# A change to a kernel

A Trainium2 kernel in raw Bass. Each change is traced through the code before it is run; then its result is given, and at the end why.

## The inputs

From the reference program:

~~~python
kernel_name = 'mk_adaln_d2_jaxref_r8_4f40ed'
~~~

The reference program's inputs, by name, type and shape:

~~~text
L0_attn_x: float32 [16, 512, 128]
L0_attn_w_attn: float32 [128, 384]
L0_attn_w_proj: float32 [128, 128]
L0_ffn_W_r: float32 [128, 128]
L0_ffn_W_k: float32 [128, 128]
L0_ffn_W_v: float32 [128, 128]
L0_ffn_mu_r: float32 [128]
L0_ffn_mu_k: float32 [128]
L0_c: float32 [16, 128]
L0_wmod: float32 [128, 768]
L1_attn_Wq: float32 [128, 128]
L1_attn_Wk: float32 [128, 128]
L1_attn_Wv: float32 [128, 128]
L1_attn_Wg: float32 [128, 128]
L1_attn_Wo: float32 [128, 128]
L1_attn_gn_w: float32 [128]
L1_attn_gn_b: float32 [128]
L1_ffn_Wqkv: float32 [384, 128]
L1_ffn_bqkv: float32 [384]
L1_ffn_Wo: float32 [128, 128]
L1_ffn_bo: float32 [128]
L1_ffn_g1: float32 [128]
L1_ffn_be1: float32 [128]
L1_ffn_g2: float32 [128]
L1_ffn_be2: float32 [128]
L1_ffn_Wg: float32 [8, 128]
L1_ffn_W1: float32 [8, 128, 512]
L1_ffn_b1: float32 [8, 512]
L1_ffn_W2: float32 [8, 512, 128]
L1_ffn_b2: float32 [8, 128]
L1_c: float32 [16, 128]
L1_wmod: float32 [128, 768]
~~~

## The kernel

This version passes the check below. Parts that the changes do not touch are left out, as marked.

~~~python
from contextlib import ExitStack
import concourse.bass as bass
from concourse import mybir
F32 = mybir.dt.float32
I32 = mybir.dt.int32
U32 = mybir.dt.uint32
ALU = mybir.AluOpType
ACT = mybir.ActivationFunctionType
AX = mybir.AxisListType
B, T, C = 16, 512, 128
P = 128
TPB = T // P
NT = B * TPB
H, D = 16, 8
# ... lines 15 to 18 left out
E, DF = 8, 512
FC = DF // P
SLOTS = 71
CAP = B * T + P
# ... lines 23 to 30 left out
def wait(e, sem, value):
    if isinstance(value, int) and value <= 0:
        return
    e.wait_ge(sem, value)
def prologue(nc, A, K):
    with ExitStack() as ctx:
# ... lines 37 to 64 left out
        def diagonals(e, g, done):
            if g >= 2:
                e.wait_ge(wg_ps, g - 1)
            e.tensor_tensor(diag[:, g % 2, :, :], K.ident[:, :].unsqueeze(1).to_broadcast([P, 4, P]),
                            gates[:, g // 4, 4 * (g % 4):4 * (g % 4) + 4].unsqueeze(2).to_broadcast([P, 4, P]),
                            ALU.mult).then_inc(done, 1)
        with nc.Block() as block:
            @block.sync
            def _(sp):
                sp.dma_start(craw[0:16, :], A["L0_c"]).then_inc(s_c, 16)
                sp.dma_start(craw[16:32, :], A["L1_c"]).then_inc(s_c, 16)
                sp.dma_start(K.ident[:, :], A["k_ident"]).then_inc(ident_in, 16)
# ... lines 77 to 85 left out
            def _(act):
# ... lines 87 to 96 left out
                act.dma_start(K.blk[:, :, :], A["k_blk"].rearrange("p (h j) -> p h j", h=H)).then_inc(s_tab, 16)
# ... lines 98 to 102 left out
                for g in range(3):
                    n = min(4, 11 - 4 * g)
                    act.wait_ge(wt_ps, g + 1)
                    act.activation(K.W[:, 4 * g:4 * g + n, :].rearrange("p a b -> p (a b)"), ps[2 + g][:, 0:n * P],
                                   ACT.Copy).then_inc(wt_done, 1)
                act.wait_ge(wt_ps, 4)
                act.activation(K.wg8[:, :], ps[5][:, 0:E], ACT.Copy).then_inc(wt_done, 1)
                for g in range(12):
                    act.wait_ge(wg_ps, g + 1)
                    act.activation(K.wgate[:, g // 4, 4 * (g % 4):4 * (g % 4) + 4, :].rearrange("p a b -> p (a b)"),
                                   ps[6 + g % 2][:, :], ACT.Copy).then_inc(wg_done, 1)
            @block.tensor
            def _(pe):
                pe.wait_ge(s_c, 32)
                pe.wait_ge(ident_in, 16)
                pe.transpose(ps[0][:, 0:32], craw[:, :], K.ident[0:32, 0:32]).then_inc(csT, 1)
# ... lines 119 to 129 left out
                for i in range(11):
# ... lines 131 to 133 left out
                    else:
                        mm = pe.transpose(o, raw[:, i, :], K.ident[:, :])
                    if i % 4 == 3 or i == 10:
                        mm.then_inc(wt_ps, 1)
                pe.transpose(ps[5][:, 0:E], raw8[:, :], K.ident[0:E, 0:E]).then_inc(wt_ps, 1)
# ... lines 139 to 162 left out
            def _(v):
# ... lines 164 to 199 left out
                for n in range(48, NT):
# ... lines 201 to 203 left out
def finish_stats_vector(v, K, var_ready, std_ready, rstd_ready, part=0, n=slice(0, NT)):
# ... lines 205 to 219 left out
def finish_stats_scalar(act, K, var_ready, std_ready, rstd_ready, part=0, n=slice(0, NT)):
# ... lines 221 to 223 left out
def tile_stats(v, K, x, n, done):
    v.bn_stats(K.bn[:, ds(n, 1), :].rearrange("p a f -> p (a f)"), x[:, ds(n, 1), :].rearrange("p a f -> p (a f)"))\
     .then_inc(done, 1)
def attention(nc, A, K, layer):
    J = 9 if layer == 0 else 8
    SC = D * J
    NP = NT // 2
    heads = [(0, 6), (6, 11), (11, 16)]
    sh, scl = (SA0, CA0) if layer == 0 else (SA1, CA1)
    K.cleared = sorted(nc.released_uncleared_semaphores)
    with ExitStack() as ctx:
        sb = lambda n, s, d=F32: ctx.enter_context(nc.sbuf_tensor(f"a{layer}_{n}", s, d))
        sem = lambda n: ctx.enter_context(nc.semaphore(f"a{layer}_{n}"))
        pb = lambda n: ctx.enter_context(nc.psum_tensor(f"a{layer}_{n}", [P, 512], F32))
        pS = [pb(f"pS{c}") for c in range(3)]
        pR, pT, pQ, pI, pO = pb("pR"), pb("pT"), pb("pQ"), pb("pI"), pb("pO")
        xn = sb("xn", [P, TPB, P])
        hT = sb("hT", [P, TPB * P])
        qk = sb("qk", [P, 2, TPB, P])
        vv = sb("vv", [P, TPB, H, J])
        kv = sb("kv", [P, TPB, H, J, D])
        tt = sb("tt", [P, TPB, H, J, D + 1])
        R = sb("R", [P, H, J])
        qT = sb("qT", [P, P])
        nd = sb("nd", [P, 2, H, J])
        rec = pO[:, 256:256 + 2 * H]
        y = sb("y", [P, 2, P])
        yT = sb("yT", [P, 2, P])
        if layer == 0:
            ea = sb("ea", [P, 2, 2 * P])
            eb = sb("eb", [P, 2, 2 * P])
            den = pO[:, 256 + 2 * H:256 + 4 * H]
            wqkv = K.wqkv0[:, :]
        else:
            ra = sb("ra", [P, 2, 2 * P])
            rb = sb("rb", [P, 2, 2 * P])
            gate = [K.wgate[:, 0, 4 * s:4 * s + 4, :].rearrange("p a f -> p (a f)") for s in range(3)]
            sq = sb("sq", [P, 2, P])
            vs = sb("vs", [P, 2 * H])
            sd = sb("sd", [P, 2 * H])
            yaff = sb("yaff", [P, 2 * P])
            wqkv = K.W[:, W_Q1:W_V1 + 1, :].rearrange("p a b -> p (a b)")
        var_ready, std_ready, rstd_ready = sem("var"), sem("std"), sem("rstd")
        half_done, tab_in = sem("half_done"), sem("tab_in")
        xn_ready, xn_T, hT_ready = sem("xn_ready"), sem("xn_T"), sem("hT_ready")
        qkv_ps, v_ready, e_ready, qk_ready = sem("qkv_ps"), sem("v_ready"), sem("e_ready"), sem("qk_ready")
        ones_set, relu_done = sem("ones_set"), sem("relu_done")
        gate_ps, gate_ready, rope_read, rope_b = sem("gate_ps"), sem("gate_ready"), sem("rope_read"), sem("rope_b")
        kv_ready, u_done, t_done, red_done = sem("kv_ready"), sem("u_done"), sem("t_done"), sem("red_done")
        p_done, r_ready, q_T, qT_ready = sem("p_done"), sem("r_ready"), sem("q_T"), sem("qT_ready")
        inter_ps, inter_ready = sem("inter_ps"), sem("inter_ready")
        den_done, rec_done, y_ready, y_T, yT_ready = (sem("den_done"), sem("rec_done"), sem("y_ready"),
                                                      sem("y_T"), sem("yT_ready"))
# ... lines 277 to 284 stand in the diff
            return t[:, ds(n, 1), :].rearrange("p a f -> p (a f)")
        def column(t, n):
            return t[:, ds(n, 1)]
        def pair(b, u, d):
            if isinstance(b, int) and not 0 <= 2 * b + u + d < NP:
                return None
            return b + (u + d) // 2, (u + d) % 2
        def known(b, d):
            return not isinstance(b, int) or b + d < B
        def qk_count(b, t):
            return 4 * b + t + 1 if layer == 0 else 2 * b + t // 2 + 1
        def act_normalise(act, b, t):
            wait(act, xn_T, 4 * b - 3 + t)
            act.activation(xn[:, t, :], tile(K.X, 4 * b + t), ACT.Identity, bias=column(K.nmr, 4 * b + t),
                           scale=column(K.rstd, 4 * b + t)).then_inc(xn_ready, 1)
        def pe_transpose_x(pe, b):
            for t in range(TPB):
                pe.wait_ge(xn_ready, 4 * b + t + 1)
                if t == 0:
                    wait(pe, hT_ready if layer == 0 else gate_ready, b)
                pe.transpose(pT[:, t * P:(t + 1) * P], xn[:, t, :], K.ident[:, :]).then_inc(xn_T, 1)
        def act_modulate(act, b):
            act.wait_ge(xn_T, 4 * b + 4)
            wait(act, qkv_ps, 4 * b)
            if layer == 1:
                wait(act, gate_ps, b)
            act.activation(hT[:, :], pT[:, :], ACT.Identity, bias=column(K.mod[:, sh, :], b),
                           scale=column(K.mod[:, scl, :], b)).then_inc(hT_ready, 1)
        def bank_of(b, t, start):
            return (pQ, pO, pI, pR)[t] if start else pQ
        def pe_qkv(pe, b, t, start=False):
            m = 4 * b + t
            pe.wait_ge(hT_ready, b + 1)
# ... lines 318 to 324 stand in the diff
            pQ = bank_of(b, t, start)
            act.wait_ge(qkv_ps, m + 1)
            wait(act, kv_ready, 2 * b - 2 + t // 2 + 1)
            if t < 3:
                wait(act, p_done, 3 * b - 3 + t + 1)
            act.activation(vv[:, t, :, 0:D], pQ[:, 2 * P:3 * P].rearrange("p (h j) -> p h j", h=H),
                           ACT.Copy).then_inc(v_ready, 1)
            if layer == 0:
                wait(act, e_ready, m - 1)
                act.activation(ea[:, t % 2, :], pQ[:, 0:2 * P], ACT.Relu, scale=-1.0).then_inc(relu_done, 1)
                act.wait_ge(relu_done, m + 1)
                wait(act, qk_ready, m - 1)
                act.activation(eb[:, t % 2, :], ea[:, t % 2, :], ACT.Exp, scale=-1.0).then_inc(e_ready, 1)
        def slot_free(e, b, t):
            wait(e, kv_ready, 2 * b - 2 + t // 2 + 1)
            wait(e, t_done, 3 * (4 * b + t - 3))
            wait(e, p_done, 3 * b - 3 + min(t + 1, 3))
            if t > 0:
                wait(e, q_T, 3 * b - 3 + t)
        def vec_qk(v, b, t, start=False):
            m = 4 * b + t
            pQ = bank_of(b, t, start)
            if layer == 0:
                v.wait_ge(e_ready, m + 1)
                v.wait_ge(v_ready, m + 1)
                slot_free(v, b, t)
                two = lambda a: a.rearrange("p (a f) -> p a f", a=2)
                v.scalar_tensor_tensor(out=qk[:, :, t, :], in0=two(pQ[:, 0:2 * P]), scalar=1.0,
                                       in1=two(eb[:, t % 2, :]), op0=ALU.add, op1=ALU.max).then_inc(qk_ready, 1)
            else:
                v.wait_ge(v_ready, m + 1)
                wait(v, qk_ready, 2 * b + t // 2)
                v.tensor_tensor(ra[:, t % 2, :], pQ[:, 0:2 * P], K.rope_c[:, t, :], ALU.mult).then_inc(rope_b, 1)
                pv = pQ[:, 0:2 * P].rearrange("p (g u i) -> p g u i", u=2, i=D // 2)
                rv = rb[:, t % 2, :].rearrange("p (g u i) -> p g u i", u=2, i=D // 2)
                sv = K.rope_s[:, t, :].rearrange("p (g u i) -> p g u i", u=2, i=D // 2)
                v.tensor_tensor(rv[:, :, 0, :], pv[:, :, 1, :], sv[:, :, 0, :], ALU.mult).then_inc(rope_b, 1)
                v.tensor_tensor(rv[:, :, 1, :], pv[:, :, 0, :], sv[:, :, 1, :], ALU.mult).then_inc(rope_read, 1)
        def pool_rope(pool, b, u):
# ... lines 364 to 366 left out
            slot_free(pool, b, t + 1)
            four = lambda r: r[:, :, :].rearrange("p t (a f) -> p a t f", a=2)
            pool.tensor_tensor(qk[:, :, t:t + 2, :], four(ra), four(rb), ALU.add).then_inc(qk_ready, 1)
        def pool_kv(pool, b, u):
            n, t = 2 * b + u, 2 * u
            pool.wait_ge(qk_ready, qk_count(b, t + 1))
            pool.wait_ge(v_ready, 4 * b + t + 2)
            wait(pool, u_done, 6 * (n - 1))
            kk = qk[:, 1, t:t + 2, :].rearrange("p t (h i) -> p (t h) i", h=H)
            rows = vv[:, t:t + 2, :, :].rearrange("p t h j -> p (t h) j")
            pool.tensor_tensor(kv[:, t:t + 2, :, :, :].rearrange("p t h j i -> p (t h) j i"),
                               kk.unsqueeze(2).to_broadcast([P, 2 * H, J, D]),
                               rows.unsqueeze(3).to_broadcast([P, 2 * H, J, D]), ALU.mult).then_inc(kv_ready, 1)
        def pe_states(pe, b, t):
            n = 4 * b + t
            pe.wait_ge(kv_ready, 2 * b + t // 2 + 1)
            flat = kv[:, t, :, :, :].rearrange("p h j i -> p (h j i)")
            for c, (h0, h1) in enumerate(heads):
# ... lines 385 to 394 stand in the diff
            wait(pe, r_ready, 3 * b + t)
            pe.wait_ge(v_ready, 4 * b + t + 1)
# ... lines 397 to 421 stand in the diff
                mm = pe.matmul(pO[:, k * P:(k + 1) * P], yT[:, k, :], tile(K.wgate[:, 0 if layer == 0 else 2, :, :], b),
                               start=True, stop=True)
            mm.then_inc(proj_ps, 1)
        def act_inter(act, b, t):
            n = 4 * b + t
            act.wait_ge(inter_ps, 3 * b + t)
            wait(act, red_done, n - 3)
            act.activation(tt[:, t, :, :, D], pI[:, 0:H * J].rearrange("p (h j) -> p h j", h=H),
# ... lines 430 to 446 stand in the diff
        def pool_gate(pool, b, u, slot):
            n = 2 * b + u
            pool.wait_ge(aff_done, n + 1)
            pool.wait_ge(gate_ready, b + 1)
            wait(pool, proj_ps, n)
            pool.tensor_tensor(yT[:, :, :].rearrange("p a f -> p (a f)"), yaff[:, :],
                               gate[slot][:, 2 * u * P:2 * (u + 1) * P], ALU.mult).then_inc(yT_ready, 1)
        def vec_product(v, b, t, c):
            n = 4 * b + t
            h0, h1 = heads[c]
            q = qk[:, 0, t, :].rearrange("p (h i) -> p h i", h=H)
            wait(v, red_done, n - 3)
            v.wait_ge(u_done, 3 * n + c + 1)
            v.tensor_tensor(tt[:, t, h0:h1, :, 0:D],
                            pS[c][:, 0:(h1 - h0) * SC].rearrange("p (h j i) -> p h j i", i=D, j=J),
                            q[:, h0:h1, :].unsqueeze(2).to_broadcast([P, h1 - h0, J, D]),
                            ALU.mult).then_inc(t_done, 1)
        def vec_state(v, b, t):
            v.wait_ge(p_done, 3 * b + t + 1)
            wait(v, inter_ps, 3 * b + t)
            v.tensor_tensor(R[:, :, :], pR[:, 0:H * J].rearrange("p (h j) -> p h j", h=H), K.blk[:, :, 0:J],
# ... lines 468 to 473 left out
        def vec_sum(v, b, t):
# ... lines 475 to 478 left out
            if t > 0:
                v.wait_ge(inter_ready, 3 * b + t)
                rows = D + 1
            wait(v, y_ready, 2 * b + t // 2)
# ... lines 483 to 496 left out
            act.wait_ge(var_done, n + 1)
            wait(act, rec_done, n)
            act.activation(sd[:, :], vs[:, :], ACT.Sqrt, bias=K.eps[:, 0:1], scale=1.0 / D).then_inc(sd_done, 1)
        def vec_var(v, b, u):
            n = 2 * b + u
            v.wait_ge(sq_done, n + 1)
            wait(v, sd_done, n)
            v.tensor_reduce(vs[:, :], sq[:, :, :].rearrange("p t (h j) -> p (t h) j", h=H), AX.X, ALU.add)\
             .then_inc(var_done, 1)
        def vec_rec(v, b, u):
            n = 2 * b + u
            wait(v, y_ready, n)
            if layer == 0:
                v.wait_ge(den_done, n + 1)
                v.reciprocal(rec, den).then_inc(rec_done, 1)
            else:
                v.wait_ge(sd_done, n + 1)
                v.reciprocal(rec, sd[:, :]).then_inc(rec_done, 1)
# ... lines 515 to 521 stand in the diff
        def vec_residual(v, b, u):
            n = 2 * b + u
            v.wait_ge(proj_ps, n + 1)
            wait(v, x_done, n)
            x = K.X[:, ds(4 * b + 2 * u, 2), :].rearrange("p a f -> p (a f)")
            v.tensor_tensor(x, pO[:, 0:2 * P], x, ALU.add).then_inc(x_done, 1)
        def vec_stats(v, b, u, k):
            v.wait_ge(x_done, 2 * b + u + 1)
            tile_stats(v, K, K.X, 4 * b + 2 * u + k, bn_done)
        def act_gate(act, b, slot):
            act.wait_ge(gate_ps, b + 1)
            wait(act, yT_ready, 2 * b - 4)
            act.activation(gate[slot], pT[:, :], ACT.Silu).then_inc(gate_ready, 1)
            act.preload_act_table_set("sqrt_and_others")
        def pe_gate(pe, b):
            pe.wait_ge(hT_ready, b + 1)
            pe.matmul(pT[:, :], K.W[:, W_G1, :], hT[:, :], start=True, stop=True).then_inc(gate_ps, 1)
# ... lines 539 to 569 stand in the diff
            if cur:
                if u == 0 and known(b, 1):
# ... lines 572 to 599 stand in the diff
            late = last and known(last[0], 1) and (last[0] + 1, 2 * last[1] + 1)
            if cur:
                vec_product(v, b, ta, 0)
            if layer == 0 and done:
                vec_stats(v, *done, 0)
            if layer == 1 and late:
                vec_qk(v, *late)
            if cur:
# ... lines 608 to 638 stand in the diff
                    vec_state(v, b, tb)
            if last:
                if layer == 1:
# ... lines 642 to 656 stand in the diff
                pe_transpose_x(pe, 0)
                for t in range(TPB):
                    pe_qkv(pe, 0, t, start=True)
                if layer == 1:
                    pe_gate(pe, 0)
                pe_states(pe, 0, 0)
                pe_transpose_x(pe, 1)
                pe.wait_ge(v_ready, 4)
                pe.wait_ge(qk_free, 4)
                for b in range(2):
                    for u in range(2):
                        pe_step(pe, b, u, first=(b == 0 and u == 0))
                with pe.Fori(2, B - 2) as b:
                    pe_step(pe, b, 0)
                    pe_step(pe, b, 1)
                for b in range(B - 2, B + 2):
                    for u in range(2):
                        pe_step(pe, b, u)
            @block.scalar
            def _(act):
                finish_stats_scalar(act, K, var_ready, std_ready, rstd_ready)
                act.wait_ge(ones_set, 1)
                for t in range(TPB):
                    act_normalise(act, 0, t)
                act_modulate(act, 0)
                for t in range(TPB):
                    act_qkv(act, 0, t, start=True)
                for t in range(TPB):
                    act_normalise(act, 1, t)
                if layer == 1:
                    act_gate(act, 0, 0)
# ... lines 688 to 690 left out
                if layer == 0:
                    with act.Fori(2, B - 2) as b:
                        act_step(act, b, 0, 0)
                        act_step(act, b, 1, 0)
                else:
                    with act.Fori(0, (B - 4) // 3) as i:
# ... lines 697 to 699 left out
                for b in range(B - 2, B + 1):
                    for u in range(2):
                        act_step(act, b, u, b, more=False)
                if layer == 1:
                    finish_stats_scalar(act, K, var_ready, std_ready, rstd_ready, 1, slice(0, 8))
            @block.vector
            def _(v):
                v.memset(vv[:, :, :, :], 1.0).then_inc(ones_set, 1)
                finish_stats_vector(v, K, var_ready, std_ready, rstd_ready)
                for t in range(TPB):
                    vec_qk(v, 0, t, start=True)
# ... lines 711 to 713 left out
                with v.Fori(2, B - 1) as b:
                    vec_step(v, b, 0)
                    vec_step(v, b, 1)
                for b in range(B - 1, B + 2):
# ... lines 718 to 720 left out
                if layer == 1:
# ... lines 722 to 724 left out
                    v.wait_ge(bn_done, 8)
                    finish_stats_vector(v, K, var_ready, std_ready, rstd_ready, 1, slice(0, 8))
            @block.gpsimd
            def _(pool):
                if layer == 1:
                    clear_semaphores(pool, K.cleared)
                    pool.tensor_tensor(K.gw[:, :], K.rows[:, 2, :], K.tab[:, 2, :], ALU.mult).then_inc(gw_ready, 1)
                    pool_rope(pool, 0, 0)
                pool_kv(pool, 0, 0)
                for b in range(2):
                    for u in range(2):
                        pool_step(pool, b, u, b)
                if layer == 0:
                    with pool.Fori(2, B - 2) as b:
                        pool_step(pool, b, 0, 0)
                        pool_step(pool, b, 1, 0)
                else:
                    with pool.Fori(0, (B - 4) // 3) as i:
# ... lines 743 to 749 stand in the diff
            def _(sp):
                if layer == 0:
                    row = lambda v: v.rearrange("(a n) -> a n", a=1)
                    sp.dma_start(K.rope_c[:, :, :], A["k_rope_c"].rearrange("(t p) n -> p t n", p=P)).then_inc(tab_in, 16)
                    sp.dma_start(K.rope_s[:, :, :], A["k_rope_s"].rearrange("(t p) n -> p t n", p=P)).then_inc(tab_in, 16)
                    sp.dma_start(K.mask[:, :], A["k_mask"]).then_inc(tab_in, 16)
                    for i, v in enumerate(("g1", "be1", "g2", "be2")):
                        sp.dma_start(K.rows[:, i, :], row(A["L1_ffn_" + v]).to_broadcast([P, P])).then_inc(tab_in, 16)
                    sp.dma_start(K.w1[:, :, 0:DF], A["L1_ffn_W1"].rearrange("e d f -> d e f")).then_inc(tab_in, 16)
                    sp.dma_start(K.w2[:, :, :, :], A["L1_ffn_W2"].rearrange("e (c p) f -> p e c f", p=P)).then_inc(tab_in, 16)
                    sp.dma_start(K.w1[:, :, DF + FC:], A["L1_ffn_b2"].rearrange("(a e) f -> a e f", a=1)
                                 .to_broadcast([P, E, P])).then_inc(tab_in, 16)
                    sp.wait_ge(tab_in, 10 * 16)
                if layer == 1:
                    by_batch = A["xs"].rearrange("(t p b) f -> b p t f", p=P, t=TPB)
                    by_group = A["xs"].rearrange("(g n p) f -> g p n f", p=P, n=4)
                    with sp.Fori(0, B - 1) as b:
                        sp.wait_ge(x_done, 2 * b + 2)
                        sp.dma_start(by_batch[ds(b, 1), :, :, :].rearrange("o p t f -> (o p) t f"),
                                     K.X[:, ds(4 * b, 4), :]).then_inc(x_out, 16)
                    for t in range(TPB):
                        sp.wait_ge(x_done, 2 * (B - 1) + t // 2 + 1)
                        sp.dma_start(by_batch[B - 1, :, t, :], K.X[:, 4 * (B - 1) + t, :]).then_inc(x_out, 16)
                        if t == 0:
                            sp.wait_ge(x_out, 16 * B)
                            for g in range(4):
                                sp.dma_start(K.X[:, 4 * g:4 * g + 4, :], by_group[g]).then_inc(x_back, 16)
                    sp.wait_ge(x_out, 16 * (B + 3))
                    sp.wait_ge(x_back, 4 * 16)
                    sp.wait_ge(gw_ready, 1)
def token_shift_ffn(nc, A, K):
    with ExitStack() as ctx:
        sb = lambda n, s, d=F32: ctx.enter_context(nc.sbuf_tensor(f"f_{n}", s, d))
        sem = lambda n: ctx.enter_context(nc.semaphore(f"f_{n}"))
        pb = lambda n: [ctx.enter_context(nc.psum_tensor(f"f_{n}{i}", [P, 512], F32)) for i in range(2)]
# ... lines 785 to 803 left out
        def act_normalise(act, b):
            for t in range(TPB):
                wait(act, xn_T, 4 * b - 3 + t)
                act.activation(xn[:, t, :], K.X[:, ds(4 * b + t, 1), :].rearrange("p a f -> p (a f)"), ACT.Identity,
                               bias=K.nmr[:, ds(4 * b + t, 1)], scale=K.rstd[:, ds(4 * b + t, 1)]).then_inc(xn_ready, 1)
# ... lines 809 to 813 left out
        def pe_h(pe, b, p):
            for t in range(TPB):
# ... lines 816 to 818 left out
                pe.transpose(pT[p][:, t * P:(t + 1) * P], xn[:, t, :], K.ident[:, :]).then_inc(xn_T, 1)
# ... lines 820 to 873 left out
        def vec_stats(v, b):
            for t in range(TPB):
                tile_stats(v, K, K.X, 4 * b + t, bn_done)
        def vec_residual(v, b, p):
            v.wait_ge(vm_ready, b + 1)
            x = K.X[:, ds(4 * b, 4), :].rearrange("p a f -> p (a f)")
            v.tensor_tensor(x, pV[p][:, :], x, ALU.add).then_inc(x_done, 1)
        def pe_rows(pe):
            pe.wait_ge(prep_set, 2)
            for e in range(E):
                at = 32 * (e % 4)
                pe.matmul(pV[e // 4][at:at + 32, :], be1[:, 0:32], K.w1[:, e, 0:DF], start=True, stop=True,
                               skip_group_check=True)
            pe.transpose(cols_ps[0][:, 0:P], K.bo[:, :], K.ident[:, :]).then_inc(rows_ps, 1)
# ... lines 888 to 892 left out
        def pe_columns(pe):
            pe.wait_ge(rows_ready, 3)
            for k in range(2):
                for c in range(FC):
                    pe.transpose(cols_ps[k][:, c * P:(c + 1) * P], b1_rows[:, k, c * P:(c + 1) * P], K.ident[:, :])
            pe.wait_ge(prep_in, 2 * 16)
            pe.transpose(b1_ps, b1_raw[:, :], K.ident[0:E * FC, 0:E * FC])
            pe.matmul(wgc_ps, mean[:, :], wg1[:, :], start=True, stop=True)
            pe.matmul(c8_ps, be1[:, :], K.wg8[:, :], start=True, stop=True)
            pe.transpose(wo_ps, K.W[:, W_FO, :], K.ident[:, :])
# ... lines 903 to 928 left out
        def there(b):
            return not isinstance(b, int) or 0 <= b < B
        def pe_step(pe, s, p):
# ... lines 932 to 937 left out
            if isinstance(s, int) and s == 1:
                pe.wait_ge(router_done, 3)
        def act_step(act, s, p):
# ... lines 941 to 946 left out
            if there(s + 3):
                act_normalise(act, s + 3)
        def vec_step(v, s, p):
# ... lines 950 to 953 left out
            if there(s - 2):
                vec_stats(v, s - 2)
            if there(s - 1):
                vec_residual(v, s - 1, 1 - p)
# ... lines 958 to 962 left out
        def run(e, step, between=None):
# ... lines 964 to 967 left out
            with e.Fori(1, B // 2 - 2) as i:
                step(e, 2 * i, 0)
                step(e, 2 * i + 1, 1)
            for s in range(B - 4, B + 1):
                step(e, s, s % 2)
        with nc.Block() as block:
# ... lines 974 to 981 left out
            def _(act):
                finish_stats_scalar(act, K, var_ready, std_ready, rstd_ready)
                act_normalise(act, 0)
                act_h(act, 0, 0)
                act_normalise(act, 1)
                act_h(act, 1, 1)
                act_normalise(act, 2)
                run(act, act_step)
            @block.vector
            def _(v):
# ... lines 992 to 997 left out
                v.wait_ge(x_done, B)
                vec_stats(v, B - 1)
# ... lines 1000 to 1015 left out
def attend_and_route(nc, A, K, slot_row, expert):
    G = NT // 4
    left = sorted(set(nc.released_uncleared_semaphores) - set(K.cleared))
    UG, RG, VG = 7, 6, 5
    with ExitStack() as ctx:
        sb = lambda n, s, d=F32: ctx.enter_context(nc.sbuf_tensor(f"m_{n}", s, d))
        sem = lambda n: ctx.enter_context(nc.semaphore(f"m_{n}"))
        pb = lambda n: ctx.enter_context(nc.psum_tensor(f"m_{n}", [P, 512], F32))
        pT, pq, pk, pS, pO = (pb(n) for n in ("pT", "pq", "pk", "pS", "pO"))
        rows_ps = ctx.enter_context(nc.psum_tensor("m_rows_ps", [P, 3 * 512], F32))
        four = lambda at: rows_ps[:, at:at + 4 * PE_].rearrange("p (t f) -> p t f", f=PE_)
        pv, pU = four(512 - 3 * PE_), four(1024 - PE_)
        pos, sums = rows_ps[:, 0:8 * E].rearrange("p (e n) -> p e n", e=E), rows_ps[:, 8 * E:9 * E]
        rc, lg, first = pS[:, 0:16], pS[:, 64:64 + 8 * E].rearrange("p (n e) -> p n e", e=E), pS[:, 128:136]
# ... lines 1030 to 1035 left out
        hT, qT = sb("hT", [P, 4 * P]), sb("qT", [P, 2, 4 * P])
# ... lines 1037 to 1047 left out
        q_ready, kc_ready, v_ready = sem("q_ready"), sem("kc_ready"), sem("v_ready")
# ... lines 1049 to 1053 left out
        before, ones, steps = (sb(n, [P, P]) for n in ("before", "ones", "steps"))
        tie, caps, ids = sb("tie", [P, E]), sb("caps", [P, E]), sb("ids", [P, NT])
# ... lines 1056 to 1080 left out
        pair = lambda r: span(r, RG)
# ... lines 1082 to 1125 left out
        def pe_T(pe, g):
            pe.wait_ge(h_ready, g + 1)
            wait(pe, hT_ready, g)
            for t in range(4):
                mm = pe.transpose(pT[:, t * P:(t + 1) * P], U[:, 4 * (g % UG) + t, :], K.ident[:, :])
            mm.then_inc(h_T, 1)
        def act_hT(act, g):
            act.wait_ge(h_T, g + 1)
            wait(act, v_ps, g)
            act.activation(hT[:, :], pT[:, :], ACT.Copy).then_inc(hT_ready, 1)
# ... lines 1136 to 1141 left out
        def pe_v(pe, g):
# ... lines 1143 to 1145 left out
            wait(pe, v_ready, g)
# ... lines 1147 to 1149 left out
        def act_q(act, g):
            act.wait_ge(q_ps, g + 1)
            wait(act, s_ps, g - 1)
            act.activation(qT[:, g % 2, :], pq[:, :], ACT.Identity, bias=K.cols[:, BQ:BQ + 1]).then_inc(q_ready, 1)
# ... lines 1154 to 1164 left out
        def act_v(act, g):
# ... lines 1166 to 1168 left out
            act.activation(v_[:, g % VG, :, :], pv, ACT.Copy).then_inc(v_ready, 1)
        def pe_scores(pe, g):
# ... lines 1171 to 1178 left out
            for t in range(4):
                for c in range(4):
                    at = t * P + 32 * c
                    mm = pe.matmul(pS[32 * c:32 * c + 32, t * P:(t + 1) * P].rearrange("p (h s) -> p h s", h=FH),
                                   qT[:, g % 2, at:at + 32], kx[:, g % 2, :, at:at + 32], start=False, stop=True,
# ... lines 1184 to 1224 left out
        def pe_values(pe, g):
            pe.wait_ge(ax_in[g % 2], 64 * (g // 2 + 1))
            pe.wait_ge(v_ready, g + 1)
            wait(pe, oT_ready, g)
            for t in range(4):
                for hd in range(FH):
                    at = t * P + 32 * hd
                    mm = pe.matmul(pO[32 * hd:32 * hd + 32, t * P:(t + 1) * P].rearrange("p (c s) -> p c s", c=4),
                                   v_[:, g % VG, t, 32 * hd:32 * hd + 32], ax[:, g % 2, :, at:at + 32],
# ... lines 1234 to 1239 left out
        def pe_out(pe, g):
            pe.wait_ge(oT_ready, g + 1)
            pe.wait_ge(v_ready, min(g + 4, G))
# ... lines 1243 to 1253 left out
        def vec_logits(v, g):
            v.wait_ge(w_ps, g + 1)
            v.wait_ge(v_ready, g + 1)
# ... lines 1257 to 1259 left out
        def vec_stats(v, g):
            v.wait_ge(u_ready, g + 1)
            wait(v, var_done, 4 * g)
            for t in range(4):
                v.bn_stats(ubn[:, t, :], S[:, 4 * (g % RG) + t, 0:P]).then_inc(bn_done, 1)
# ... lines 1265 to 1270 left out
        def act_places(act, g):
# ... lines 1272 to 1275 left out
            act.activation(S[:, ring(g), TO], ids[:, 4 * g:4 * g + 4], ACT.Copy).then_inc(place_done, 1)
        def act_rstd(act, r):
# ... lines 1278 to 1282 left out
            act.activation(S[:, pair(r), RS], uln[:, 0:n], ACT.Exp, scale=-0.5).then_inc(rstd_done, 1)
        def vec_choose(v, link, r):
# ... lines 1285 to 1293 left out
            v.scalar_tensor_tensor(out=S[:, pair(r), MR], in0=umv[:, half(r), 0], scalar=-1.0, in1=S[:, pair(r), RS],
                                   op0=ALU.mult, op1=ALU.mult).then_inc(mr_done, 1)
            link(v.tensor_tensor(lgn, raw[:, half(r), :], by_e(S[:, pair(r), RS], n), ALU.mult))
# ... lines 1297 to 1300 left out
            link(v.tensor_reduce(first[:, 0:n], lgn, AX.X, ALU.max))
            link(v.tensor_tensor(mine, ties, by_e(first[:, 0:n], n), ALU.is_equal))
# ... lines 1303 to 1312 left out
        def vec_dest(v, link, r):
            n, at = tiles(r), 4 * (groups(r)[0] % 2)
# ... lines 1315 to 1323 left out
            v.tensor_copy(dest[:, groups(r)[0] // 2 % 2, at:at + n], posf[:, 0:n]).then_inc(dest_ready, 1)
            if r < G // 2:
                link(v.tensor_copy(hot[:, :, 0], upto[:, :, 8]))
        def write_pad(q, e):
            at = q.value_load(pad_at[0:1, e:e + 1], min_val=0, max_val=E * CAP - P)
            q.dma_start(A["ys"][ds(at, P), :], pad).then_inc(pads_out, 16)
        def pool_row(pool, g, t):
# ... lines 1331 to 1338 left out
            at = 4 * (g % 2) + t
            pool.indirect_dma_start(out=A["ys"], out_offset=bass.IndirectOffsetOnAxis(ap=dest[:, g // 2 % 2, at:at + 1], axis=0),
# ... lines 1341 to 1362 left out
        def act_step(act, s):
# ... lines 1364 to 1390 left out
            if 0 <= s - RG < SLOTS - NT:
                at = E * CAP + P * (s - RG)
                act.dma_start(A["ys"][at:at + P, :], A["k_pad"]).then_inc(pads_out, 16)
# ... lines 1394 to 1399 left out
        def vec_step(v, s, link):
            if there(s - 2):
                vec_u(v, s - 2)
                vec_logits(v, s - 2)
                vec_stats(v, s - 2)
# ... lines 1405 to 1460 left out
        def run(e, step, before={}):
# ... lines 1462 to 1465 left out
        with nc.Block() as block:
            @block.sync
            def _(sp):
# ... lines 1469 to 1492 left out
                sp.wait_ge(pads_out, 16 * (E + SLOTS - NT))
# ... lines 1494 to 1507 left out
            def _(v):
# ... lines 1509 to 1519 left out
                def after_step(k):
# ... lines 1521 to 1524 left out
                    v.memset(pad[:, TO:TO + 1], float(B * T)).then_inc(pads_ready, 1)
# ... lines 1526 to 1554 left out
def run_experts(nc, A, K, slot_row, expert, out):
    ROWS = 20
    with ExitStack() as ctx:
        sb = lambda n, s, d=F32: ctx.enter_context(nc.sbuf_tensor(f"x_{n}", s, d))
        sem = lambda n: ctx.enter_context(nc.semaphore(f"x_{n}"))
        pb = lambda n: ctx.enter_context(nc.psum_tensor(f"x_{n}", [P, 512], F32))
# ... lines 1561 to 1563 left out
        yT, w1, hT = sb("yT", [P, 2, P]), sb("w1", [P, 4, DF + FC + P]), sb("hT", [P, 2, DF])
# ... lines 1565 to 1569 left out
        y_T, yT_ready, w1_ready, h_ps, h_act, h_vec, z_ps = (
            sem(n) for n in ("y_T", "yT_ready", "w1_ready", "h_ps", "h_act", "h_vec", "z_ps"))
# ... lines 1572 to 1579 left out
        def sp_rows(sp, j):
            at = sp.value_load(slot_row[0:1, j:j + 1], min_val=0, max_val=E * CAP + P * (SLOTS - NT - 1))
# ... lines 1582 to 1585 left out
            sp.dma_start(yl[:, j % ROWS, :], A["ys"][ds(at, P), :]).then_inc(y_in[j % ROWS], 16)
        def act_yn(act, j):
            y_arrived(act, j)
            wait(act, y_T, j - 5)
# ... lines 1590 to 1593 left out
        def pe_T(pe, j):
            pe.wait_ge(yn_ready, j + 1)
            wait(pe, yT_ready, j - 1)
            pe.transpose(pT[j % 2][:, 0:P], yn[:, j % 6, :], K.ident[:, :]).then_inc(y_T, 1)
        def act_yT(act, j):
            act.wait_ge(y_T, j + 1)
            wait(act, h_ps, j - 1)
            act.activation(yT[:, j % 2, :], pT[j % 2][:, 0:P], ACT.Copy).then_inc(yT_ready, 1)
        def act_w1(act, j):
# ... lines 1603 to 1606 left out
            act.activation(w1[:, j % 4, :], K.w1[:, ds(e, 1), :].rearrange("p a f -> p (a f)"), ACT.Copy)\
# ... lines 1608 to 1616 left out
        def pe_h(pe, j):
            pe.wait_ge(yT_ready, j + 1)
# ... lines 1619 to 1621 left out
            for c in range(FC):
                p = (pA, pB)[c // 2][j % 2][:, (c % 2) * P:(c % 2 + 1) * P]
                mm = pe.matmul(p, w1[:, j % 4, c * P:(c + 1) * P], yT[:, j % 2, :], start=True, stop=True)
# ... lines 1625 to 1685 left out
        def pool_places(pool, r):
            n, at = min(4, SLOTS - 4 * r), 4 * r % ROWS
            for j in range(4 * r, 4 * r + n):
                y_arrived(pool, j)
            pool.tensor_copy(place[:, 4 * r:4 * r + n], yl[:, at:at + n, TO]).then_inc(place_ready, 1)
        def pool_scatter(pool, j):
            pool.wait_ge(o_ready, j + 1)
            pool.wait_ge(place_ready, j // 4 + 1)
            pool.indirect_dma_start(out=token_rows, out_offset=bass.IndirectOffsetOnAxis(ap=place[:, j:j + 1], axis=0),
                                    in_=o[:, j % 4, :], in_offset=None, bounds_check=B * T - 1, oob_is_err=False)\
                .then_inc(z_out[j % 4], 16)
        with nc.Block() as block:
# ... lines 1698 to 1723 left out
            def _(act):
# ... lines 1725 to 1728 left out
                act_yT(act, 0)
                act_yT(act, 1)
                act_h(act, 0)
                for j in range(SLOTS):
                    if j + 2 < SLOTS:
                        act_yT(act, j + 2)
# ... lines 1735 to 1768 left out
def constants():
# ... lines 1770 to 1777 left out
    k["k_pad"][:, TO] = B * T
# ... lines 1779 to 1781 left out
    k["k_blk"] = np.repeat((i[:, None] // D == np.arange(H)[None, :]).astype(np.float32), 9, axis=1)
# ... lines 1783 to 1787 left out
    gam = 1.0 - 2.0 ** (-5.0 - np.arange(H))
# ... lines 1789 to 1798 left out
    k["k_ids"] = (T * (i[:, None] % B) + i[:, None] // B + P // B * np.arange(NT)[None, :]).astype(np.float32)
# ... lines 1800 to 1807 left out
def build(nc, A, out):
    K = Kept()
    with ExitStack() as ctx:
        sb = lambda n, s, d=F32: ctx.enter_context(nc.sbuf_tensor(n, s, d))
        sem = lambda n: ctx.enter_context(nc.semaphore(n))
        K.X = sb("X", [P, NT, P])
        K.bn, K.diff, K.var, K.std = sb("bn", [P, NT, 6]), sb("diff", [P, NT]), sb("var", [P, NT]), sb("std", [P, NT])
        K.rstd, K.nmr, K.eps = sb("rstd", [P, NT]), sb("nmr", [P, NT]), sb("eps", [P, 1])
        K.ident, K.utri = sb("ident", [P, P]), sb("utri", [P, P])
        K.W = sb("W", [P, 11, P])
        K.wg8, K.cols, K.mod, K.tab = sb("wg8", [P, E]), sb("cols", [P, 10]), sb("mod", [P, 6, B]), sb("tab", [P, 3, P])
        K.gw = sb("gw", [P, P])
        K.bo, K.rows, K.mask = sb("bo", [P, P]), sb("rows", [P, 4, P]), sb("mask", [2, P + 32])
        K.kx, K.ax = sb("kx", [P, 2, FH, 4 * P]), sb("ax", [P, 2, 4, 4 * P])
        K.wv, K.wo, K.c8 = sb("wv", [P, PE_]), sb("wo", [P, PE_]), sb("c8", [P, E])
        K.w1, K.w2 = sb("w1", [P, E, DF + FC + P]), sb("w2", [P, E, FC, P])
        K.x_in = [sem(f"x_in{g}") for g in range(4)]
        with ExitStack() as early:
            sb2 = lambda n, s, d=F32: early.enter_context(nc.sbuf_tensor(n, s, d))
            K.wgate = sb2("wgate", [P, 3, B, P])
            K.wqkv0, K.wo1, K.cmat = sb2("wqkv0", [P, 3 * P]), sb2("wo1", [P, P]), sb2("cmat", [P, P])
            K.blk = sb2("blk", [P, H, 9])
# ... lines 1830 to 1843 left out
def kernel(**inputs):
# ... lines 1845 to 1856 left out
    A["xs"] = nc.dram_tensor("xs", (B * T, C), F32, kind="Internal").ap()
    A["ys"] = nc.dram_tensor("ys", (E * CAP + (SLOTS - NT) * P, ROW), F32, kind="Internal").ap()
    out = nc.dram_tensor("out_0_dram", (B, T, C), F32, kind="ExternalOutput").ap()
# ... lines 1860 to 1862 left out
~~~

## The check

Each version is built for the chip and then run in the instruction-level simulator with its race detector on. The run must end, and the outputs must be finite and agree with the reference within bounds. A version can fail by a data race, a semaphore race, a deadlock, NaN or inf, wrong values, a read of memory that it has not written, or a refusal by the build. The simulator fills memory that was never written with NaN and refuses most reads of bytes that still belong to an earlier tile.

## Change 1, to the kernel above

~~~diff
--- before.py
+++ after.py
@@ -277,8 +277,8 @@
         aff_done, sq_done, var_done, sd_done = sem("aff_done"), sem("sq_done"), sem("var_done"), sem("sd_done")
         proj_ps, x_done, bn_done, x_out = sem("proj_ps"), sem("x_done"), sem("bn_done"), sem("x_out")
         gw_ready, x_back = sem("gw_ready"), sem("x_back")
-        YT = H * J
-        QT = 3 * P
+        QT = H * J
+        YT = QT + P
         yT_read = yT_ready if layer == 0 else aff_done
         qk_free = qk_ready if layer == 0 else rope_read
         def tile(t, n):
@@ -318,7 +318,6 @@
             if not start:
                 wait(pe, v_ready, m)
                 wait(pe, qk_free, m)
-                wait(pe, qT_ready, 3 * b - 3 + t)
             pe.matmul(bank_of(b, t, start)[:, 0:3 * P], hT[:, t * P:(t + 1) * P], wqkv, start=True, stop=True).then_inc(qkv_ps, 1)
         def act_qkv(act, b, t, start=False):
             m = 4 * b + t
@@ -385,10 +384,12 @@
                 wait(pe, t_done, 3 * (n - 1) + c + 1)
                 pe.matmul(pS[c][:, 0:(h1 - h0) * SC], K.utri[:, :], flat[:, h0 * SC:h1 * SC],
                           start=True, stop=True).then_inc(u_done, 1)
+        def y_issued(b, t):
+            return 4 * b + t - 4 if layer == 0 else 2 * b + t // 2 - 2
         def pe_inter(pe, b, t):
             pe.wait_ge(qT_ready, 3 * b + t)
             pe.wait_ge(r_ready, 3 * b + t)
-            wait(pe, yT_read, 2 * b + t // 2 - (1 if t % 2 else 2))
+            wait(pe, yT_read, y_issued(b, t))
             pe.matmul(pI[:, 0:H * J], qT[:, :], R[:, :, :].rearrange("p h j -> p (h j)"),
                       start=True, stop=True).then_inc(inter_ps, 1)
         def pe_state_sum(pe, b, t):
@@ -397,25 +398,26 @@
             pe.matmul(pR[:, 0:H * J], qk[:, 1, t, :], vv[:, t, :, :].rearrange("p h j -> p (h j)"),
                       start=(t == 0), stop=True, skip_group_check=True).then_inc(p_done, 1)
         def pe_transpose_q(pe, b, t):
-            m = 4 * b + 4 + t - 1
-            if isinstance(b, int):
-                m = min(m, NT)
-            pe.wait_ge(v_ready, m)
             pe.wait_ge(qk_ready, qk_count(b, t))
-            pe.wait_ge(qk_free, m)
+            wait(pe, inter_ready, 3 * b + t - 1)
             wait(pe, qT_ready, 3 * b + t - 1)
-            pe.transpose(pQ[:, QT:QT + P], qk[:, 0, t, :], K.ident[:, :]).then_inc(q_T, 1)
-        def pe_transpose_y(pe, at, b, u):
-            n = 2 * at[0] + at[1]
-            pe.wait_ge(y_ready, n + 1)
-            wait(pe, yT_read, n)
-            wait(pe, inter_ready, min(3 * b + 2 * u, 3 * B) if isinstance(b, int) else 3 * b + 2 * u)
-            for k in range(2):
-                tr = pe.transpose(pI[:, YT + k * P:YT + (k + 1) * P], y[:, k, :], K.ident[:, :])
-            tr.then_inc(y_T, 1)
+            wait(pe, yT_read, y_issued(b, t - 1))
+            pe.transpose(pI[:, QT:QT + P], qk[:, 0, t, :], K.ident[:, :]).then_inc(q_T, 1)
+        def evacuated(pe, b, t):
+            wait(pe, inter_ready, min(3 * b + t, 3 * B) if isinstance(b, int) else 3 * b + t)
+            wait(pe, qT_ready, min(3 * b + t, 3 * B) if isinstance(b, int) else 3 * b + t)
+            wait(pe, yT_read, y_issued(b, t))
+        def pe_transpose_y(pe, at, b, t):
+            pe.wait_ge(y_ready, 2 * at[0] + at[1] + 1)
+            evacuated(pe, b, t)
+            if layer == 0:
+                pe.transpose(pI[:, YT:YT + P], y[:, t % 2, :], K.ident[:, :]).then_inc(y_T, 1)
+            else:
+                pe.transpose(pI[:, YT:YT + P], y[:, 0, :], K.ident[:, :])
+                pe.transpose(pI[:, YT + P:YT + 2 * P], y[:, 1, :], K.ident[:, :]).then_inc(y_T, 1)
         def pe_project(pe, b, u):
             n = 2 * b + u
-            pe.wait_ge(yT_ready, n + 1)
+            pe.wait_ge(yT_ready, 2 * n + 2 if layer == 0 else n + 1)
             wait(pe, x_done, n)
             pe.wait_ge(y_ready, min(n + 2, NP) if isinstance(b, int) else n + 2)
             for k in range(2):
@@ -430,17 +432,16 @@
                            ACT.Copy).then_inc(inter_ready, 1)
         def act_qT(act, b, t):
             act.wait_ge(q_T, 3 * b + t)
-            if known(b, 1):
-                act.wait_ge(qkv_ps, 4 * b + 4 + t)
             wait(act, inter_ps, 3 * b + t - 1)
-            act.activation(qT[:, :], pQ[:, QT:QT + P], ACT.Copy).then_inc(qT_ready, 1)
-        def act_yT(act, b, u):
+            act.activation(qT[:, :], pI[:, QT:QT + P], ACT.Copy).then_inc(qT_ready, 1)
+        def act_yT(act, b, u, k=0):
             n = 2 * b + u
-            act.wait_ge(y_T, n + 1)
             if layer == 0:
+                act.wait_ge(y_T, 2 * n + k + 1)
                 wait(act, proj_ps, n)
-                act.activation(yT[:, :, :].rearrange("p a f -> p (a f)"), pI[:, YT:YT + 2 * P], ACT.Copy).then_inc(yT_ready, 1)
+                act.activation(yT[:, k, :], pI[:, YT:YT + P], ACT.Copy).then_inc(yT_ready, 1)
             else:
+                act.wait_ge(y_T, n + 1)
                 wait(act, yT_ready, n)
                 act.activation(yaff[:, :], pI[:, YT:YT + 2 * P], ACT.Identity, bias=K.cols[:, GN_B:GN_B + 1],
                                scale=K.cols[:, GN_W:GN_W + 1]).then_inc(aff_done, 1)
@@ -515,7 +516,7 @@
         def vec_y(v, b, u):
             n = 2 * b + u
             v.wait_ge(rec_done, n + 1)
-            wait(v, y_T, n)
+            wait(v, y_T, 2 * n if layer == 0 else n)
             v.tensor_tensor(y[:, :, :].rearrange("p t (h j) -> p (t h) j", h=H),
                             nd[:, :, :, 0:D].rearrange("p t h j -> p (t h) j"),
                             rec.unsqueeze(2).to_broadcast([P, 2 * H, D]), ALU.mult).then_inc(y_ready, 1)
@@ -539,31 +540,34 @@
         def pe_step(pe, b, u, first=False):
             ta, tb = 2 * u, 2 * u + 1
             cur, back, out = pair(b, u, 0), pair(b, u, -2), pair(b, u, -3)
-            if cur and not first:
-                pe_states(pe, b, ta)
-            if out:
-                pe_project(pe, *out)
             if cur:
+                if not first:
+                    pe_states(pe, b, ta)
                 if ta > 0:
                     pe_inter(pe, b, ta)
                 pe_state_sum(pe, b, ta)
-                pe_transpose_q(pe, b, ta + 1)
                 if known(b, 1):
                     pe_qkv(pe, b + 1, ta)
-            if back:
-                pe_transpose_y(pe, back, b, u)
+            if out:
+                pe_project(pe, *out)
+            if cur and layer == 1 and u == 0 and known(b, 1):
+                pe_gate(pe, b + 1)
+            if back and layer == 0:
+                pe_transpose_y(pe, back, b, ta)
             if cur:
-                if layer == 1 and u == 0 and known(b, 1):
-                    pe_gate(pe, b + 1)
+                pe_transpose_q(pe, b, ta + 1)
                 pe_states(pe, b, tb)
                 pe_inter(pe, b, tb)
                 if tb < 3:
                     pe_state_sum(pe, b, tb)
-                    pe_transpose_q(pe, b, tb + 1)
                 if known(b, 1):
                     pe_qkv(pe, b + 1, tb)
                 if u == 1 and known(b, 2):
                     pe_transpose_x(pe, b + 2)
+            if back:
+                pe_transpose_y(pe, back, b, tb)
+            if cur and tb < 3:
+                pe_transpose_q(pe, b, tb + 1)
         def act_step(act, b, u, phase, more=True):
             ta, tb = 2 * u, 2 * u + 1
             cur, last, back = pair(b, u, 0), pair(b, u, -1), pair(b, u, -2)
@@ -572,28 +576,30 @@
                     act_modulate(act, b + 1)
                 if ta > 0:
                     act_inter(act, b, ta)
-                if more:
-                    act_normalise(act, b + 2, ta)
-                act_qT(act, b, ta + 1)
                 if known(b, 1):
                     act_qkv(act, b + 1, ta)
-            if back:
-                act_yT(act, *back)
+                act_qT(act, b, ta + 1)
+            if back and layer == 0:
+                act_yT(act, *back, 0)
+            if more:
+                act_normalise(act, b + 2, ta)
             if layer == 1 and last:
                 act_square(act, *last)
             if cur:
                 act_inter(act, b, tb)
-                if more:
-                    act_normalise(act, b + 2, tb)
             if layer == 1 and last:
                 act_sd(act, *last)
             if cur:
+                if known(b, 1):
+                    act_qkv(act, b + 1, tb)
                 if tb < 3:
                     act_qT(act, b, tb + 1)
-                if known(b, 1):
-                    act_qkv(act, b + 1, tb)
-                if layer == 1 and u == 0 and known(b, 1):
-                    act_gate(act, b + 1, (phase + 1) % 3)
+            if more:
+                act_normalise(act, b + 2, tb)
+            if back:
+                act_yT(act, *back, 1)
+            if cur and layer == 1 and u == 0 and known(b, 1):
+                act_gate(act, b + 1, (phase + 1) % 3)
         def vec_step(v, b, u):
             ta, tb = 2 * u, 2 * u + 1
             cur, last, out, done = pair(b, u, 0), pair(b, u, -1), pair(b, u, -3), pair(b, u, -4)
@@ -608,31 +614,31 @@
                 vec_product(v, b, ta, 1)
             if layer == 0 and late:
                 vec_qk(v, *late)
-            if out:
-                vec_residual(v, *out)
             if cur:
                 vec_product(v, b, ta, 2)
             if last:
                 vec_sum(v, last[0], 2 * last[1])
             if cur:
                 vec_state(v, b, ta)
+            if out:
+                vec_residual(v, *out)
             if last:
                 vec_sum(v, last[0], 2 * last[1] + 1)
+            if cur and known(b, 1):
+                vec_qk(v, b + 1, ta)
             if cur:
                 vec_product(v, b, tb, 0)
             if layer == 0 and last:
                 vec_den(v, *last)
             if cur:
                 vec_product(v, b, tb, 1)
-                if known(b, 1):
-                    vec_qk(v, b + 1, ta)
+            if layer == 0 and done:
+                vec_stats(v, *done, 1)
             if last:
                 if layer == 0:
                     vec_rec(v, *last)
                 else:
                     vec_var(v, *last)
-            if layer == 0 and done:
-                vec_stats(v, *done, 1)
             if cur:
                 vec_product(v, b, tb, 2)
                 if tb < 3:
@@ -642,15 +648,15 @@
                     vec_rec(v, *last)
                 vec_y(v, *last)
         def pool_step(pool, b, u, phase):
-            last, back, ahead = pair(b, u, -1), pair(b, u, -2), pair(b, u, 1)
+            last, out, ahead = pair(b, u, -1), pair(b, u, -3), pair(b, u, 1)
             if last:
                 pool_halve(pool, *last)
+            if layer == 1 and out:
+                pool_gate(pool, *out, (phase + (u - 3) // 2) % 3)
             if ahead:
                 if layer == 1:
                     pool_rope(pool, *ahead)
                 pool_kv(pool, *ahead)
-            if layer == 1 and back:
-                pool_gate(pool, *back, (phase - 1) % 3)
         with nc.Block() as block:
             @block.tensor
             def _(pe):
@@ -743,7 +749,7 @@
                         for k in range(3):
                             pool_step(pool, 3 * i + 2 + k, 0, 2 + k)
                             pool_step(pool, 3 * i + 2 + k, 1, 2 + k)
-                for b in range(B - 2, B + 1):
+                for b in range(B - 2, B + 2):
                     for u in range(2):
                         pool_step(pool, b, u, b)
             @block.sync
~~~

### Trace

**Step 1. The diff in order.**
- Constants: `QT = H * J`, `YT = QT + P`. The q transpose moves from bank pQ to bank pI.
- `pe_qkv`: drops the `qT_ready` wait.
- `y_issued` is new and is used in `pe_inter`.
- `pe_transpose_q`: targets pI; drops `v_ready` and `qk_free`, gains `inter_ready` and `yT_read`.
- `evacuated` is new. `pe_transpose_y` does one tile per call in layer 0 and two in layer 1; `pe_project` waits for `yT_ready` 2n+2 in layer 0.
- `act_qT` reads pI; `act_yT` gains `k`; `vec_y` waits for `y_T` 2n in layer 0.
- `pe_step`, `act_step`, `vec_step` are reordered. `pool_step` runs `pool_gate` one pair later and ahead of rope; its tail runs to B+1.

**Step 2. Columns of pI.** Layer 0 has J=9, so inter is 0:144, q is 144:272, y is 272:400. Layer 1 has J=8: inter 0:128, q 128:256, y 256:512. Layer 0 with two y tiles would reach 528, but its branch reads and writes only `YT:YT+P`. Everything fits in 512 fp32. Each write into pI is a complete result; the accumulation with `start=(t == 0)` is in pR. By the Trainium skill's PSUM page, a start flag clears bits and not data, so a later write does not destroy unread neighbours.

**Step 3. Can PE write pI while ACT reads it?** The PSUM page makes any overlap in bank and quadrant an error, disjoint columns included. PE order on pI in layer 0:
- u=0: y(0), q(1), inter(1), y(1), q(2).
- u=1: inter(2), y(2), q(3), inter(3), y(3).

Counts: after inter(t), `inter_ps` is 3b+t; after q(t), `q_T` is 3b+t. The y transposes before slot (b,t) number 4b+t-4, since pair (b-1,u) is n=2b-2+u. `y_issued` equals that.

For b=5:
- y(0) waits inter 15, qT 15, yT 16; all earlier ones are issued and counted.
- q(1) waits inter 15, qT 15, yT 16, so it does not wait for y(0) to be read.

Question: can ACT be reading y(0) while q(1) is written? ACT runs `act_qT(act, b, ta + 1)` before `act_yT(act, *back, 0)`, and the first waits `q_T` 16, so the y read starts only after q(1) lands. Closed by that order.

**Step 4. Remaining writes at b=5.**
- inter(1) waits qT 16 and yT 17, which includes y(0). Inter 15 was waited for by q(1).
- y(1) waits inter 16, qT 16, yT 17.
- q(2) waits inter 16, qT 16, yT `y_issued(5,1)` = 17. y(1) is excluded, but ACT again runs qT(2) before `act_yT(..., 1)`.
- inter(2) waits qT 17, yT 18, which includes y(1).
- y(2) waits inter 17, qT 17, yT 18. q(3) follows under the same ACT order; inter(3) waits qT 18, yT 19.
- y(3) waits inter 18, yT 19.
- y(0) of b=6 waits inter 18, qT 18, yT 20, including y(3).

**Step 5. Layer 1.** One y pair per step, after inter(tb). Before it the count is 2b-2+u, which is `y_issued`. At b=5: q(1) waits aff 8, inter(1) 8, y waits 8, q(2) waits 8 with ACT reading q first; inter(2) and q(3) wait 9; y waits 9; q(1) of b=6 waits 10. All reads are covered. `then_inc` on only the second transpose is enough, because matmuls complete in program order by the TensorE page.

**Step 6. First and last trips.** At b=0 `back` is None and the `y_issued` values are negative, so `wait` skips them. The start pass puts `pe_qkv(0,2)` in pI; PE waits `v_ready` 4 and `qk_free` 4 before any step writes pI. At b=16, `evacuated` clamps both counts to 48; y(0) waits yT 60, y(1) waits 61. ACT runs to b=16 and reads pairs 30 and 31. PE at b=17, u=0 projects pair 31.

**Step 7. pQ without the removed waits.** Only `pe_qkv` writes pQ after the start. It keeps `v_ready` m and `qk_free` m, covering the ACT and Vector reads of m-1. The transpose's source `qk[:, 0, t]` still has `qk_ready`. Its overwrite is held by `q_T` in `slot_free`. `qT` is overwritten only after `inter_ps` 3b+t-1.

**Step 8. pO.** At step (b,u) project has n=2b+u-3 and waits `y_ready` n+2, so Vector's rec read of pair n+1 is over. The next rec is pair n+2, in Vector step (b,u), after `vec_residual`, which waits `proj_ps` n+1. The moved residual still precedes `vec_den`, `vec_rec` and `vec_y`. It now follows the first `vec_sum`, whose output line is left out; no printed line places it in pO.

**Step 9. y and yT in layer 0.** `y[:, t % 2]` takes 0 at ta and 1 at tb. `vec_y` waits 2n transposes, all earlier pairs. `act_yT` waits `proj_ps` n before overwriting yT; project of n-1 is earlier in the same PE step. Project n waits 2n+2, both tiles.

**Step 10. Pool gate.** At (b,0) out is pair 2b-3 of batch b-2 with slot phase-2; at (b,1) it is pair 2b-2 of batch b-1 with slot phase-1. Both match batch mod 3. `act_gate(b+1)` reuses batch b-2's slot and waits `yT_ready` 2b-2, exactly pair 2b-3 finished. The tail at b=17, u=0 gives pair 31, slot 15 mod 3 = 0; u=1 gives 32, None. `yaff` is reused after `yT_ready` n. The old tail to B would have missed pair 31.

**Step 11. Is there a cycle?** Layer 1, step (b,1):
- Pool gate 2b-2 needs aff 2b-1 (ACT step (b,0)) and `proj_ps` 2b-2 (PE step (b,0)).
- PE project waits that gate; Vector residual waits project.
- `vec_qk(b+1,2)` needs `qk_ready` 2b+3, from `pool_rope(b+1,0)`. That needs `vec_qk(b+1,1)`, run late but earlier in this Vector step, and t_done 12b+6, already reached.
- `act_gate(b+1)` at the end of (b,0) needs pair 2b-3, whose aff came in ACT step (b-1,1).

No edge points forward. `pool_halve`'s waits are left out; the pair it handles finished its products in the previous step.

**Step 12. The other moved instructions.** `vec_qk(b+1,ta)` before product(tb) needs t_done 3(4b+ta+1), kv 2b+u+1, p_done 3b+ta+1 and, at ta=2, q_T 3b+2; all come earlier. It also needs `act_qkv(b+1,ta)`, which ACT now issues before qT. PE qkv(b+1,tb) needs that `vec_qk`, before product(tb). `pe_transpose_x(b+2)` stands before y(3), and ACT's `act_normalise(b+2,3)` before `act_yT(...,1)`, so neither waits on the other's successor. `pe_gate` moves up, after `hT_ready` b+2; pT was read by modulate. Square needs the second `vec_sum`, behind residual and project, which need no later ACT work.

**Step 13. Forecast.** No fault was found. The riskiest access is the q transpose written into pI while a y tile there is unread; `act_qT` standing before `act_yT`, behind `q_T`, closes it. Remaining doubt lies in the omitted bodies of `pool_halve` and `vec_sum`. A pass is expected.

Verdict before the run: it passes the check (chance of passing: 84 in 100).

### Result

The version passed the check. It also gave the right result on a Trainium2 chip.

## Why change 1 passed

A near version deadlocked:

~~~text
DeadlockException: Deadlock detected!
simulate(): machine quiescent with 8 timeline(s) still parked — deadlock:
  Core 0: PE waits for ACT, ACT waits for PE.
  The program has branches, so an instruction said to be still to come may never run.
  Core 0: PE is stuck at I-598 (Matmult, kernel.py:305): a0_xn_ready (Sem133) is 15 and must be >= 16. ACT I-1268 (Activation, kernel.py:298) would add 1, but comes 2 instructions after I-1265, where ACT is stuck; 4 more instructions would add to it.
[cut]
~~~

From that version to this one:

~~~diff
--- before.py
+++ after.py
@@ -595,8 +595,8 @@
                 if tb < 3:
                     act_qT(act, b, tb + 1)
+            if more:
+                act_normalise(act, b + 2, tb)
             if back:
                 act_yT(act, *back, 1)
-            if more:
-                act_normalise(act, b + 2, tb)
             if cur and layer == 1 and u == 0 and known(b, 1):
                 act_gate(act, b + 1, (phase + 1) % 3)
~~~

The easiest place to break is the new order around `pe_transpose_x(pe, b + 2)`. In PE's u=1 step it stands before `pe_transpose_y(pe, back, b, tb)`, and its last tile waits for `xn_ready` 4(b+2)+4.

ACT must therefore issue `act_normalise(act, b + 2, tb)` before `act_yT(act, *back, 1)`, which waits for the y transpose that PE issues afterwards. The passing version has that order.

The near version swaps the two. At b=0 `back` is None, so the first trip that can stop is b=1, u=1 in layer 0. PE needs `xn_ready` 4·3+4 = 16 and has 15, exactly the message's numbers for PE I-598. ACT I-1265 is likely `act_yT(act, 0, 1, 1)`. It needs `y_T` 2·1+1+1 = 4, while by the code PE has issued only three: two in step (1,0) and one in (1,1). The missing increment, ACT I-1268 at `act_normalise`, stands behind it.

The deciding rule comes from the code: each queue runs its waits in order, so a producer must not stand behind a wait on its own consumer's later work. The message confirms the PE–ACT cycle.

The shared bank pI holds by a similar order, `act_qT` before `act_yT`, beside the counts of `evacuated`. The PSUM page makes any same-bank, same-quadrant overlap of PE and ACT an error.

The trace in hindsight. The forecast was right. Step 12 decided the case against the near version: it pairs `pe_transpose_x(b+2)` before y(3) with `act_normalise(b+2,3)` before `act_yT(...,1)`. Steps 3 to 5 closed the bank overlap, and their counts recompute, for example `yT_read` 16 at q(1) and 20 at the next batch's y(0) for b=5. Step 13 ranked the bank overlap as riskiest; a reversed `act_qT` order was not run. Some statements rested on left-out lines, among them the waits of `pool_halve` and the first waits of `pool_rope` in step 11, the output of `vec_sum` in step 8, and what `act_square` needs in step 12. The pass shows that none of them stopped or spoiled this run.

To carry over. When transposes and their evacuations are reordered on two in-order queues, list the waits of both queues for one middle step and check that every increment PE awaits stands on ACT before any wait for a PE instruction issued later. Do this also for work on a different bank, such as `pe_transpose_x(pe, b + 2)` in pT, and for the normalise that feeds it.
